# A change to a kernel

A Trainium2 kernel in raw Bass for eight cores. Each change is traced through the code before it is run; then its result is given, and at the end why.

## The inputs

From the reference program:

~~~python
kernel_name = 'mk_decoder_preln_d1_seqx_r4_9e0da5'
~~~

The reference program's inputs, by name, type and shape, before any split over the cores:

~~~text
x: float32 [32, 128, 256]
ctx_1024: float32 [32, 128, 256]
L0_attn_time_decay: float32 [256]
L0_attn_time_first: float32 [256]
L0_attn_time_mix_k: float32 [1, 1, 256]
L0_attn_time_mix_v: float32 [1, 1, 256]
L0_attn_time_mix_r: float32 [1, 1, 256]
L0_attn_W_key: float32 [256, 256]
L0_attn_W_value: float32 [256, 256]
L0_attn_W_receptance: float32 [256, 256]
L0_attn_W_output: float32 [256, 256]
L0_xattn_Wi: float32 [256, 256]
L0_xattn_bi: float32 [256]
L0_xattn_Wg: float32 [256, 256]
L0_xattn_bg: float32 [256]
L0_xattn_A: float32 [256, 256]
L0_xattn_Bm: float32 [256, 256]
L0_xattn_Wo: float32 [256, 256]
L0_xattn_bo: float32 [256]
L0_xattn_decay: float32 [1, 16, 1]
L0_ffn_w_gate: float32 [1024, 256]
L0_ffn_w_up: float32 [1024, 256]
L0_ffn_w_down: float32 [256, 1024]
~~~

## The kernel

This version passes the check below. Parts that the changes do not touch are left out, as marked.

~~~python
from collections import namedtuple
from contextlib import ExitStack
import concourse.bass as bass
from concourse import mybir
F32 = mybir.dt.float32
F16 = mybir.dt.float16
BF16 = mybir.dt.bfloat16
ALU = mybir.AluOpType
ACT = mybir.ActivationFunctionType
AX = mybir.AxisListType
CORES = 8
BATCH, T, D = 32, 128, 256
# ... lines 13 to 15 left out
H = D // P
# ... lines 17 to 26 left out
RATIO_MAX = 2.0 ** 64
PRE_SCALE = 64.0
STEPS = [32, 32, 32, 32]
NCH = len(STEPS)
SMAX = max(STEPS)
TOKMAX = SMAX * B
Chunk = namedtuple("Chunk", "c p steps n first end seg set")
def make_chunks():
    out, t, seen = [], 0, {}
    for c, s in enumerate(STEPS):
        k = seen.get(s, 0)
        seen[s] = k + 1
        out.append(Chunk(c, c % 2, s, s * B, t, t + s, s + 1, (s, k % 2)))
        t += s
    return out
CHUNKS = make_chunks()
# ... lines 43 to 60 stand in the diff
def ring_done(g):
    return 1 + RING_READY + sum(at <= g for at in RING_STEPS)
COLS = ["decay_rate", "first", "mix_k", "mix_v", "mix_r", "bi", "bg", "retain"]
def wait(eng, sem, value):
    if value > 0:
        eng.wait_ge(sem, value)
def run(step, start, pre, post, late, once, end):
    for piece, *part in start:
        piece(*part)
    for g in range(T):
        if step is not None:
            step(CHUNKS[[s.end > g for s in CHUNKS].index(True)], g)
        for at, piece, *part in once:
            if at == g:
                piece(*part)
        for s in CHUNKS[:-1]:
            for at, piece, *part in (late if s.c == NCH - 2 else post):
                if s.end + at == g:
                    piece(s, *part)
        for s in CHUNKS[1:]:
# ... lines 81 to 87 left out
def weight_pieces(piece, at, which=pieces(0, 1, 2)):
    assert len(at) == len(which)
    return [(g, piece, *mj) for g, mj in zip(at, which)]
SUM_START = pieces(0)
SUM_SCALAR = pieces(1, part=slice(0, 4)) + pieces(2, part=slice(0, 7))
SUM_VECTOR = pieces(1, part=slice(4, 8)) + pieces(2, part=slice(7, 8))
def decoder_layer(nc, x_d, ctx_d, cols_d, wk_d, wv_d, wr_d, wo_d, wi_d, wg_d, a_d, bm_d, wx_d,
                  bo_d, gate_d, up_d, down_d, out_d):
    with ExitStack() as ctx:
# ... lines 97 to 113 left out
        wk, wv, wr, wo, wi, wg, wx = (sb(n, [P, H, D]) for n in ("wk", "wv", "wr", "wo", "wi", "wg", "wx"))
# ... lines 115 to 126 left out
        warm = sb("warm", [P, WARM_N], F16)
        nhalf, eps = sb("nhalf", [P, 1]), sb("eps", [P, 1])
        magic, magic16, nmagic16 = (sb(n, [P, 1]) for n in ("magic", "magic16", "nmagic16"))
        wdec, nfirst, bgh = sb("wdec", [P, H]), sb("nfirst", [P, H]), sb("bgh", [P, H])
# ... lines 131 to 134 left out
        dec_seg = {n: sb(f"dec_seg{n}", [P, H, B, n + 1]) for n in sorted(set(STEPS))}
        kseg, vseg, oseg, aseg, bseg, bvseg, pseg, qseg = (
            {s: seg_tile(n, s) for s in SETS}
            for n in ("kseg", "vseg", "oseg", "aseg", "bseg", "bvseg", "pseg", "qseg"))
        taur1 = step_tile("taur1", FIRST.set)
        dif = [{s: step_tile(f"dif{i}", s) for s in SETS} for i in range(3)]
# ... lines 141 to 143 left out
        ret_dec = {n: sb(f"ret_dec{n}", [P, H, B, n + 1]) for n in sorted(set(STEPS))}
# ... lines 145 to 151 left out
        xk_now, xkT = (sb(n, [P, H, FIRST.n]) for n in ("xk_now", "xkT"))
# ... lines 153 to 168 left out
        ld_w = {n: sem(f"ld_{n}") for n in ("wk", "wv", "wr", "wo", "wi", "wg", "a", "bm", "wx")}
        ld_ffn = sems("ld_gate", "ld_up", "ld_down")
        zeroed, s_const, s_ident16, s_exp_w, s_cols, s_wdec, s_seg = sems(
            "zeroed", "s_const", "s_ident16", "s_exp_w", "s_cols", "s_wdec", "s_seg")
# ... lines 173 to 184 left out
        s_dif = sems("s_dif_decay", "s_dif_key", "s_dif_bonus")
        s_kvr = sems("s_k", "s_v", "s_r")
        s_o, s_exp, s_q, s_p, s_bv, carried_o = sems("s_o", "s_exp", "s_q", "s_p", "s_bv", "carried_o")
        carried_q, carried_p, carried_r = sems("carried_q", "carried_p", "carried_r")
        s_fq, s_den, s_rec, s_fp, s_num, s_numg, s_y = sems("s_fq", "s_den", "s_rec", "s_fp", "s_num", "s_numg", "s_y")
        pe_att, s_x2, s_x2bo, pe_xn2T = sems("pe_att", "s_x2", "s_x2bo", "pe_xn2T")
        s_csq, s_retr, s_ret, pe_inp, s_inp, pe_gate, s_tau, s_ginp = sems(
            "s_csq", "s_retr", "s_ret", "pe_inp", "s_inp", "pe_gate", "s_tau", "s_ginp")
        s_hi, s_lo, pe_rec, s_state = sems("s_hi", "s_lo", "pe_rec", "s_state")
        s_ring = sem("s_ring")
        s_taur1, s_silu = sems("s_taur1", "s_silu")
        pe_wx, s_x3, s_am3, s_amc, s_ramc, s_qs, s_xqm, pe_xqT, s_xqT = sems(
            "pe_wx", "s_x3", "s_am3", "s_amc", "s_ramc", "s_qs", "s_xqm", "pe_xqT", "s_xqT")
        pe_gu, s_th, s_eg, s_h, s_amh, s_amax, s_hmax, s_rmax, s_qh = sems(
            "pe_gu", "s_th", "s_eg", "s_h", "s_amh", "s_amax", "s_hmax", "s_rmax", "s_qh")
# ... lines 200 to 206 stand in the diff
            return t[:].rearrange("p h b t -> p (h b t)")
        def by_tb(t):
            return t.rearrange("p h b t -> p h t b")
        def tokens(t, s):
            return t[:, :, 0:s.n].rearrange("p h (t b) -> p h t b", b=B)
        def halves(ps, s):
            return ps[:, 0:H * s.n].rearrange("p (h n) -> p h n", h=H)
        def kvr_bank(s, i):
            return (ps_x, ps_f, ps_gu[0])[i] if s.c == 0 else ps_a
        def triples(first, n):
            a = first % RING * B * H * 3
            return ps_ring[:, a:a + n * B * H * 3].rearrange("p (b h i) -> p b h i", h=H, i=3)
        def spare_bank(g):
            return ps_rec[1 - CHUNKS[[s.end > g for s in CHUNKS].index(True)].p]
        def hidden_bank(s, u):
            return (*ps_gu, ps_a, ps_x)[u] if s is LAST else ps_gu[u % 2]
        def as_hbt(ps, s):
            return ps[:, 0:H * s.n].rearrange("p (h t b) -> p h b t", h=H, t=s.steps)
        def recs(chunks):
            return (len(REC_PARTS) - 1) * (chunks - 1) + 1 if chunks else 0
        def difference(eng, s, m):
            wait(eng, s_o, s.c + 1)
            before, now = hb(oseg[s.set][:, :, :, 0:s.steps]), hb(oseg[s.set][:, :, :, 1:s.seg])
            k = hb(kseg[s.set][:, :, :, 1:s.seg])
            a, b = ((before, now), (k, now), (before, k))[m]
            eng.tensor_tensor(hb(dif[m][s.set][:]), a, b, ALU.subtract).then_inc(s_dif[m], 1)
        def numerator(eng, s):
            wait(eng, s_fp, s.c + 1)
            eng.tensor_tensor(hb(num[s.set][:]), hb(fp[s.set][:]), hb(vseg[s.set][:, :, :, 1:s.seg]),
                               ALU.add).then_inc(s_num, 1)
        def weighted(eng, s):
            eng.tensor_tensor(hb(bvseg[s.set][:, :, :, 1:s.seg]), hb(bseg[s.set][:, :, :, 1:s.seg]),
                              hb(vseg[s.set][:, :, :, 1:s.seg]), ALU.mult).then_inc(s_bv, 1)
        def quotient(eng, s):
            wait(eng, s_numg, s.c + 1)
            wait(eng, s_rec, recs(s.c + 1))
            eng.tensor_tensor(tokens(yT[s.p], s), by_tb(numg[s.set][:]), by_tb(rec[s.set][:]),
                               ALU.mult).then_inc(s_y, 1)
        def normalise(eng, s, k, src, dst):
            n = s.n
            wait(eng, s_rs[k], s.c + 1)
            eng.tensor_scalar(dst, src, mv[k][s.p][0:n, 0:1], rs[k][s.p][0:n, 0:1], ALU.subtract, ALU.mult)\
                .then_inc(s_xn[k], 1)
        def norm1(eng, s):
            normalise(eng, s, 0, xin[0:s.n, s.c, :], xn1[s.p][0:s.n])
        def norm2(eng, s):
            normalise(eng, s, 1, x2[s.p][0:s.n], xn2[s.p][0:s.n])
        def gated_inp(eng, s):
            wait(eng, s_tau, s.c + 1)
            w = slice(0, s.n)
            eng.tensor_tensor(ginp[s.p][:, :, w], tau[s.p][:, :, w], inp[s.p][:, :, w], ALU.mult).then_inc(s_ginp, 1)
        def centre3(eng, s):
            wait(eng, s_mv[2], s.c + 1)
            eng.tensor_scalar(xc3[s.p][0:s.n], x3[s.p][0:s.n], mv[2][s.p][0:s.n, 0:1], None, ALU.subtract)\
                .then_inc(s_xn[2], 1)
        block = ctx.enter_context(nc.Block())
        @block.sync
        def _(sp):
            def load_x(s):
                sp.dma_start(xin[0:s.n, s.c, :], x_d[s.first * B:s.end * B]).then_inc(ld_x[s.c], 16)
            def weight(name, t, src):
# ... lines 268 to 275 stand in the diff
            weight("a", a32, a_d)
            weight("bm", ab, bm_d)
            sp.dma_start(bo[:], bo_d).then_inc(ld_bo, 16)
            weight("wi", wi, wi_d)
            weight("wg", wg, wg_d)
            for m, src in enumerate((gate_d, up_d, down_d)):
                sp.dma_start(w_in[:, m, :], src).then_inc(ld_ffn[m], 16)
            weight("wx", wx, wx_d)
            for s in CHUNKS[2:]:
                load_x(s)
            for s in CHUNKS:
                sp.wait_ge(s_out, s.c + 1)
                sp.dma_start(out_d[s.first * B:s.end * B], ot[s.p][0:s.n, :]).then_inc(stored[s.c], 16)
            for s in CHUNKS:
                sp.wait_ge(stored[s.c], 16)
        @block.gpsimd
        def _(pool):
# ... lines 293 to 299 left out
            first = CHUNKS[0].set
# ... lines 301 to 306 left out
            for k in SETS:
                pool.memset(aseg[k][:, :, :, 0:1], 0.0)
            pool.wait_ge(zeroed, 1)
            pool.affine_select(out=ident[:], in_=ident[:], compare_op=ALU.not_equal, fill=1.0, base=0,
                               pattern=[[-1, P]], channel_multiplier=1).then_inc(s_const, 1)
            pool.wait_ge(s_const, 1)
            pool.tensor_scalar(ident16[:], ident[:], 1.0, 0.0, ALU.mult, ALU.add).then_inc(s_ident16, 1)
            def on_pool(piece):
                return lambda s, *part: piece(pool, s, *part)
            def denominator(s):
                wait(pool, s_fq, s.c + 1)
                pool.tensor_scalar(hb(den[s.set][:]), hb(fq[s.set][:]), 2.0, 2.0, ALU.mult, ALU.add).then_inc(s_den, 1)
            def rstd(s, k):
                n = s.n
                wait(pool, s_mv[k], s.c + 1)
                pool.tensor_tensor(ve[k][s.p][0:n], mv[k][s.p][0:n, 1:2], eps[0:n], ALU.add).then_inc(s_ve[k], 1)
                wait(pool, s_ve[k], s.c + 1)
                pool.tensor_tensor(rs[k][s.p][0:n], ve[k][s.p][0:n], nhalf[0:n], ALU.pow).then_inc(s_rs[k], 1)
            def gate_scales(s):
# ... lines 326 to 329 left out
                pool.tensor_scalar(sgh[p][0:n], amc[p][0:n], w_127[0:n, 0:1], 2.0 if s is LAST else 1.0, ALU.mult,
                                   ALU.mult).then_inc(s_sgh, 1)
                wait(pool, s_sgh, s.c + 1)
                pool.tensor_scalar(hsc[p][0:n], amc[p][0:n], w_127[0:n, 1:2],
                                   1.0 if s is LAST else sgh[p][0:n, 0:1], ALU.mult, ALU.mult).then_inc(s_hsc, 1)
            def down_scale(s):
# ... lines 336 to 340 left out
            def mix_weights_r(now):
                if now:
                    pool.wait_ge(ld_small, 16)
                    pool.wait_ge(ld_w["wr"], 16)
# ... lines 345 to 347 left out
                for h in range(H):
                    share = cols[:, 4, h:h + 1] if now else unmix[:, 2, h:h + 1]
                    last = pool.tensor_scalar(dst[:, h], wr[:, h], share, 0.0, ALU.mult, ALU.add)
                last.then_inc(done, 1)
            def carry(s, t_from, t_to, ready, done):
# ... lines 353 to 355 left out
                pool.tensor_copy(hb(t_to[CHUNKS[s.c + 1].set][:, :, :, 0:1]),
                                 hb(t_from[s.set][:, :, :, s.steps:s.seg])).then_inc(done, 1)
            def weigh(s):
                wait(pool, s_exp, 3 * s.c + 2)
                wait(pool, s_kvr[1], s.c + 1)
                weighted(pool, s)
            def gate_y(s):
                wait(pool, s_taur1, s.c + 1)
                wait(pool, s_num, s.c + 1)
                pool.tensor_tensor(hb(numg[s.set][:]), hb(taur1[:]), hb(num[s.set][:]), ALU.mult).then_inc(s_numg, 1)
            def residual_bias(s):
# ... lines 367 to 369 left out
                pool.tensor_tensor(x2bo[0:s.n, s.c], x2[s.p][0:s.n], bo[0:s.n], ALU.add).then_inc(s_x2bo, 1)
            def ternary(m, j):
                pool.wait_ge(s_wclip, WPIECES * m + j + 1)
                w = slice(j * WP, (j + 1) * WP)
                pool.tensor_scalar(w_q[:, m, w], w_in[:, m, w], -MAGIC, 1.0, ALU.add, ALU.mult).then_inc(s_wq, 1)
            run(None, start=[
                (rstd, FIRST, 0), (mix_weights_r, True), (mix_weights_r, False), (rstd, SECOND, 0),
                (numerator, pool, FIRST), (gate_y, FIRST),
                (carry, FIRST, oseg, kseg, s_o, carried_o), (carry, FIRST, qseg, bseg, s_q, carried_q),
                (carry, FIRST, pseg, bvseg, s_p, carried_p), (rstd, FIRST, 1),
                (carry, FIRST, rseg, cseg, s_retr, carried_r),
            ], pre=[
                (-49, rstd, 0), (-30, on_pool(difference), 0), (-29, on_pool(difference), 1),
                (-28, on_pool(difference), 2), (-25, weigh), (-25, denominator), (-21, on_pool(numerator)),
                (-18, on_pool(quotient)), (-13, rstd, 1), (-5, carry, pseg, bvseg, s_p, carried_p), (-4, residual_bias),
                (-3, carry, qseg, bseg, s_q, carried_q), (-3, carry, oseg, kseg, s_o, carried_o),
# ... lines 386 to 398 stand in the diff
            def step(s, g):
                k = g - s.first
                wait(act, pe_rec, g + 1)
                if g == 0 or g in RING_STEPS:
                    act.wait_ge(s_ring, ring_done(g))
                if g == T - 1:
                    state = states[s.p][:, :, k * B:(k + 1) * B]
                else:
                    state = triples(g + 1, 1)[:, :, :, 2].rearrange("p b h -> p h b")
                act.activation(state, halves(ps_rec[s.p], s)[:, :, k * B:(k + 1) * B], ACT.Tanh,
                               scale=1.0 / PRE_SCALE).then_inc(s_state, 1)
            def mix_weights_now(i):
                act.wait_ge(ld_w[("wk", "wv")[i]], 16)
                for h in range(H):
                    last = act.activation(w_now[i][:, h], (wk, wv)[i][:, h], ACT.Copy, scale=cols[:, 2 + i, h:h + 1])
                last.then_inc(s_w_now[i], 1)
            def denominator(s):
                wait(act, s_fq, s.c + 1)
                act.activation(den[s.set][:], fq[s.set][:], ACT.Copy, scale=2.0, bias=2.0).then_inc(s_den, 1)
            def square_ctx(s):
                if s.c == 0:
                    act.wait_ge(ld_ctx, 16)
                act.activation(hb(cseg[s.set][:, :, :, 1:s.seg]), hb(cin[:, :, :, s.first:s.end]), ACT.Square)\
                    .then_inc(s_csq, 1)
            def evac_norm(s):
                wait(act, pe_xnT, s.c + 1)
                if s is FIRST:
                    act.activation(xnT[:, 0, B:B + s.end * B], halves(ps_a, s)[:, 0], ACT.Copy).then_inc(s_xnT_half, 1)
                    act.activation(xnT[:, 1, B:B + s.end * B], halves(ps_a, s)[:, 1], ACT.Copy).then_inc(s_xnT, 1)
                    return
                act.activation(xnT[:, :, B + s.first * B:B + s.end * B], halves(ps_a, s), ACT.Copy)\
                    .then_inc(s_xnT, 1)
            def evac_k(s):
                wait(act, pe_kvr[0], s.c + 1)
                act.activation(kseg[s.set][:, :, :, 1:s.seg], as_hbt(kvr_bank(s, 0), s), ACT.Copy).then_inc(s_kvr[0], 1)
            def evac_v(s):
                wait(act, pe_kvr[1], s.c + 1)
                act.activation(vseg[s.set][:, :, :, 1:s.seg], as_hbt(kvr_bank(s, 1), s), ACT.Copy).then_inc(s_kvr[1], 1)
            def evac_r(s):
                wait(act, pe_kvr[2], s.c + 1)
                act.activation(taur[s.set][:], as_hbt(kvr_bank(s, 2), s), ACT.Tanh, scale=0.5).then_inc(s_kvr[2], 1)
            def one_more(s):
# ... lines 441 to 449 stand in the diff
                last.then_inc(s_exp, 1)
            def exp_key(s):
                wait(act, s_dif[1], s.c + 1)
                act.activation(hb(bseg[s.set][:, :, :, 1:s.seg]), hb(dif[1][s.set][:]), ACT.Exp).then_inc(s_exp, 1)
            def exp_bonus(s):
                wait(act, s_dif[2], s.c + 1)
                for h in range(H):
                    last = act.activation(ratio[s.set][:, h], dif[2][s.set][:, h], ACT.Exp, bias=nfirst[:, h:h + 1])
                last.then_inc(s_exp, 1)
            def evac_inp(s):
                wait(act, pe_inp, s.c + 1)
                for h in range(H):
                    last = act.activation(inp[s.p][:, h, 0:s.n], halves(ps_x, s)[:, h], ACT.Identity,
                                          bias=cols[:, 5, h:h + 1])
                last.then_inc(s_inp, 1)
# ... lines 465 to 470 left out
            def weight_sum(m, j):
                act.wait_ge(ld_ffn[m], 16)
                k = (SUM_START + SUM_SCALAR).index((m, j))
# ... lines 474 to 489 left out
            def silu_tanh(s, u):
# ... lines 491 to 500 left out
                act.activation(eg_last[:, u], hidden_bank(s, u)[0:s.n, 0:UW], ACT.Silu, scale=sgh[s.p][0:s.n, 0:1])\
                    .then_inc(s_silu, 1)
            def take_silu_table():
                act.activation(idle[:], nhalf[:], ACT.Silu)
            def quantise_h(s, q):
                wait(act, s_qh, s.c + 1)
                wait(act, pe_hqT, HALVES * (s.c - 1) + q + 1)
                w = slice(q * INNER // HALVES, (q + 1) * INNER // HALVES)
                act.activation(hqm[0:s.n, w], hid[0:s.n, w], ACT.Identity, scale=qh[0:s.n, 0:1],
                               bias=magic16[0:s.n, 0:1]).then_inc(s_hq[q], 1)
            def evac_hq(s, q):
                k = NK // HALVES
                wait(act, pe_hqT, HALVES * s.c + q + 1)
                wait(act, pe_dn, s.c)
                act.activation(hqT[:, k * q:k * (q + 1), 0:s.n],
                               ps_gu[q][:, 0:k * s.n].rearrange("p (k n) -> p k n", k=k),
# ... lines 517 to 528 stand in the diff
                (26, silu_tanh, 3),
# ... lines 530 to 536 stand in the diff
        @block.vector
        def _(dve):
            dve.memset(warm[:], 0.0).then_inc(s_warm, 1)
            for n in dec_seg:
                dve.memset(dec_seg[n][:], 0.0)
            dve.memset(ones[:], 1.0).then_inc(s_seg, 1)
            for n in ret_dec:
                dve.memset(ret_dec[n][:], 0.0).then_inc(s_retdec, 1)
            dve.memset(triples(0, RING), 0.0).then_inc(s_ring, 1)
            dve.wait_ge(s_ident16, 1)
            for q in range(2):
                dve.memset(gs_hi[q][:, :, :, 0:1], -1.0)
            def step(s, g):
                if g == 0:
                    return
                q, k = g % 2, g - s.first
                wait(dve, s_state, g)
                dve.scalar_tensor_tensor(out=gs_hi[q][:, :, :, 2],
                                         in0=tau[s.p][:, :, k * B:(k + 1) * B].rearrange("p h b -> p b h"), scalar=1.0,
                                         in1=triples(g, 1)[:, :, :, 2], op0=ALU.add, op1=ALU.mult).then_inc(s_hi, 1)
                wait(dve, s_hi, g)
                dve.tensor_tensor_scan(gs_lo[q].rearrange("p b h i -> p (b h i)"),
                                       triples(g, 1).rearrange("p b h i -> p (b h i)"),
                                       gs_hi[q].rearrange("p b h i -> p (b h i)"), 0.0, ALU.mult, ALU.subtract)\
                    .then_inc(s_lo, 1)
            def fill(j):
                g = GROUP * j
                s = CHUNKS[[s.end > g for s in CHUNKS].index(True)]
# ... lines 565 to 568 left out
                dve.tensor_scalar(triples(g, GROUP)[:, :, :, 1].rearrange("p b h -> p h b"),
                                  tau[s.p][:, :, k:k + GROUP * B], 1.0, None, ALU.add).then_inc(s_ring, 1)
            def keep(first, last):
                s = CHUNKS[[s.end >= first for s in CHUNKS].index(True)]
# ... lines 573 to 576 left out
            def keep_group(j):
                g = GROUP * j
                keep(g + (g in [0] + [s.end for s in CHUNKS]), g + GROUP - 1)
            def constants():
                dve.wait_ge(ld_small, 16)
                dve.wait_ge(s_seg, 1)
# ... lines 583 to 585 left out
                dve.tensor_scalar(wdec[:], wdec[:], -1.0, None, ALU.mult).then_inc(s_wdec, 1)
                dve.wait_ge(s_wdec, 1)
                for n in dec_seg:
                    for h in range(H):
                        dve.tensor_scalar(dec_seg[n][:, h, :, 1:], dec_seg[n][:, h, :, 1:], wdec[:, h:h + 1], None,
                                          ALU.add)
                    last = dve.memset(dec_seg[n][:, :, :, 0:1], NEG)
                last.then_inc(s_seg, 1)
            def retention_decay():
                dve.wait_ge(s_retdec, len(ret_dec))
                for n in ret_dec:
                    for h in range(H):
                        last = dve.tensor_scalar(ret_dec[n][:, h, :, 1:], ret_dec[n][:, h, :, 1:], cols[:, 7, h:h + 1],
                                                 None, ALU.add)
                last.then_inc(s_seg, 1)
            def retention(s):
                wait(dve, s_csq, s.c + 1)
                wait(dve, carried_r, s.c)
                if s.c == 0:
                    dve.wait_ge(s_seg, 3)
                dve.tensor_tensor_scan(flat(rseg[s.set]), flat(ret_dec[s.steps]), flat(cseg[s.set]), 0.0,
                                       ALU.mult, ALU.add).then_inc(s_retr, 1)
            def recurrence_weights(part):
                if part == 0:
                    dve.wait_ge(ld_w["a"], 16)
                    dve.wait_ge(ld_w["bm"], 16)
                    dve.scalar_tensor_tensor(out=ab[:], in0=a32[:], scalar=0.5, in1=ab[:], op0=ALU.mult, op1=ALU.add)\
# ... lines 613 to 620 left out
                else:
                    dve.wait_ge(s_ahi, 1)
                    dve.scalar_tensor_tensor(out=a_lo[:], in0=an[:], scalar=-1.0, in1=a_hi[:], op0=ALU.mult,
                                             op1=ALU.subtract).then_inc(s_alo, 1)
            def weight_sum(m, j):
                dve.wait_ge(ld_ffn[m], 16)
                dve.tensor_reduce(w_sum[:, m, j:j + 1], w_in[:, m, j * WP:(j + 1) * WP], AX.X, ALU.add,
                                  apply_absolute_value=True).then_inc(s_wsum_vector, 1)
            def weight_totals(m0, m1):
                dve.wait_ge(s_wsum, len([m for m, _ in SUM_START + SUM_SCALAR if m < m1]))
                dve.wait_ge(s_wsum_vector, len([m for m, _ in SUM_VECTOR if m < m1]))
                dve.tensor_reduce(w_tot[:, m0:m1], w_sum[:, m0:m1, :], AX.X, ALU.add).then_inc(s_wpart, 1)
            def weight_scales(m0, m1):
# ... lines 634 to 641 left out
                dve.reciprocal(w_rec[:, m0:m1], w_mean[:, m0:m1]).then_inc(s_wscale, 1)
# ... lines 643 to 651 left out
            def on_dve(piece):
                return lambda s: piece(dve, s)
            def stats1(s):
                wait(dve, ld_x[s.c], 16)
                stats(s, 0, xin[0:s.n, s.c, :])
            def unmixed():
                dve.wait_ge(ld_small, 16)
                dve.tensor_scalar(unmix[:], cols[:, 2:5, :], -1.0, 1.0, ALU.mult, ALU.add).then_inc(s_unmix, 1)
            def mix_keys(s):
                dve.wait_ge(s_unmix, 1)
                for h in range(H):
                    dve.wait_ge((s_xnT_half, s_xnT)[h], 1)
                    dve.tensor_scalar(xk_now[:, h], xnT[:, h, B:B + s.n], cols[:, 2, h:h + 1], None, ALU.mult)\
                        .then_inc(s_xk_now, 1)
                    dve.wait_ge(s_xk_now, h + 1)
                    dve.scalar_tensor_tensor(out=xkT[:, h], in0=xnT[:, h, 0:s.n], scalar=unmix[:, 0, h:h + 1],
                                             in1=xk_now[:, h], op0=ALU.mult, op1=ALU.add).then_inc(s_xkT, 1)
            def weigh(s):
                wait(dve, s_exp, 3 * s.c + 2)
                wait(dve, s_kvr[1], s.c + 1)
                weighted(dve, s)
            def mix_weights_before(i):
                dve.wait_ge(s_unmix, 1)
                dve.wait_ge(ld_w[("wk", "wv")[i]], 16)
                for h in range(H):
                    last = dve.tensor_scalar(w_before[i][:, h], (wk, wv)[i][:, h], unmix[:, i, h:h + 1], None, ALU.mult)
                last.then_inc(s_w_before[i], 1)
            def scan_max(s):
                if s.c == 0:
                    dve.wait_ge(s_seg, 3)
                wait(dve, s_kvr[0], s.c + 1)
# ... lines 683 to 688 stand in the diff
                dve.tensor_tensor_scan(flat(qseg[s.set]), flat(aseg[s.set]), flat(bseg[s.set]), 0.0,
                                       ALU.mult, ALU.add).then_inc(s_q, 1)
            def scan_p(s):
                wait(dve, s_bv, s.c + 1)
                wait(dve, carried_p, s.c)
                dve.tensor_tensor_scan(flat(pseg[s.set]), flat(aseg[s.set]), flat(bvseg[s.set]), 0.0,
                                       ALU.mult, ALU.add).then_inc(s_p, 1)
            def bonus_q(s):
                wait(dve, s_exp, 3 * s.c + 3)
                wait(dve, s_q, s.c + 1)
                dve.scalar_tensor_tensor(out=hb(fq[s.set][:]), in0=hb(ratio[s.set][:]), scalar=RATIO_MAX,
                                         in1=hb(qseg[s.set][:, :, :, 0:s.steps]), op0=ALU.min, op1=ALU.mult)\
                    .then_inc(s_fq, 1)
            def bonus_p(s):
                wait(dve, s_p, s.c + 1)
                dve.scalar_tensor_tensor(out=hb(fp[s.set][:]), in0=hb(ratio[s.set][:]), scalar=RATIO_MAX,
                                         in1=hb(pseg[s.set][:, :, :, 0:s.steps]), op0=ALU.min, op1=ALU.mult)\
                    .then_inc(s_fp, 1)
            def reciprocal(s, j):
                wait(dve, s_den, s.c + 1)
                a, b = REC_PARTS[j:j + 2] if s.c else (REC_PARTS[0], REC_PARTS[-1])
                w = slice(*(H * B * s.steps * i // REC_PARTS[-1] for i in (a, b)))
                dve.reciprocal(flat(rec[s.set])[:, w], flat(den[s.set])[:, w])\
                    .then_inc(s_rec, 1)
            def gate_y(s):
                wait(dve, s_kvr[2], s.c + 1)
                wait(dve, s_num, s.c + 1)
                dve.scalar_tensor_tensor(out=hb(numg[s.set][:]), in0=hb(taur[s.set][:]), scalar=1.0,
                                         in1=hb(num[s.set][:]), op0=ALU.add, op1=ALU.mult).then_inc(s_numg, 1)
            def residual1(s):
                wait(dve, pe_att, s.c + 1)
                wait(dve, s_x2bo, s.c - 1)
                dve.tensor_tensor(x2[s.p][0:s.n], xin[0:s.n, s.c, :], ps_x[0:s.n, 0:D], ALU.add).then_inc(s_x2, 1)
            def stats2(s):
                wait(dve, s_x2, s.c + 1)
                stats(s, 1, x2[s.p][0:s.n])
            def retained(s):
                wait(dve, pe_xn2T, s.c + 1)
                wait(dve, s_retr, s.c + 1)
                dve.tensor_tensor(tokens(ret[s.p], s),
                                  ps_x[:, 0:H * s.n].rearrange("p (h t b) -> p h t b", h=H, b=B),
                                  by_tb(rseg[s.set][:, :, :, 1:s.seg]), ALU.mult).then_inc(s_ret, 1)
            def residual2(s):
                wait(dve, pe_wx, s.c + 1)
                wait(dve, s_x2bo, s.c + 1)
                dve.tensor_tensor(x3[s.p][0:s.n], ps_f[0:s.n, 0:D], x2bo[0:s.n, s.c], ALU.add).then_inc(s_x3, 1)
# ... lines 735 to 741 left out
            def scales3(s):
# ... lines 743 to 748 left out
                dve.reciprocal(ramc[p][0:n], amc[p][0:n]).then_inc(s_ramc, 1)
# ... lines 750 to 752 left out
            def quantise_x(s):
                wait(dve, s_qs, s.c + 1)
                dve.tensor_scalar(xqm[s.p][0:s.n], xc3[s.p][0:s.n], qs[s.p][0:s.n, 0:1], MAGIC16, ALU.mult, ALU.add)\
                    .then_inc(s_xqm, 1)
            def gate_silu(s, u):
                wait(dve, s_th, UNITS * s.c + u + 1)
                wait(dve, s_h, UNITS * s.c + u - 1)
                dve.scalar_tensor_tensor(out=eg[u % 2][0:s.n], in0=th[u % 2][0:s.n], scalar=1.0,
                                         in1=hidden_bank(s, u)[0:s.n, 0:UW], op0=ALU.add, op1=ALU.mult)\
                    .then_inc(s_eg, 1)
            def hidden(s, u):
# ... lines 764 to 772 left out
            def hidden_max(s, u):
# ... lines 774 to 779 left out
            def hidden_scales(s):
# ... lines 781 to 786 left out
                dve.reciprocal(rmax[0:n], hmax[s.p][0:n]).then_inc(s_rmax, 1)
# ... lines 788 to 792 left out
            def residual3(s):
# ... lines 794 to 797 left out
                dve.scalar_tensor_tensor(out=ot[s.p][0:s.n], in0=ps_x[0:s.n, 0:D], scalar=dq[s.p][0:s.n, 0:1],
                                         in1=x3[s.p][0:s.n], op0=ALU.mult, op1=ALU.add).then_inc(s_out, 1)
            def quantise_h1(s):
                q = HALVES - 1
                wait(dve, s_qh, s.c + 1)
                wait(dve, pe_hqT, HALVES * s.c)
                w = slice(q * INNER // HALVES, (q + 1) * INNER // HALVES)
                dve.tensor_scalar(hqm[0:s.n, w], hid[0:s.n, w], qh[0:s.n, 0:1], MAGIC16, ALU.mult, ALU.add)\
                    .then_inc(s_hq[q], 1)
            def evac_hq1(s):
                q, k = HALVES - 1, NK // HALVES
                wait(dve, pe_hqT, HALVES * (s.c + 1))
                wait(dve, pe_dn, s.c)
                dve.tensor_scalar(hqT[:, k * q:k * (q + 1), 0:s.n],
                                  ps_gu[q][:, 0:k * s.n].rearrange("p (k n) -> p k n", k=k), -MAGIC16, None, ALU.add)\
# ... lines 813 to 844 stand in the diff
                + [(s.end, keep, s.end, s.end) for s in CHUNKS[:-1]]
                + weight_pieces(weight_sum, SUM_AT_VECTOR, SUM_VECTOR) + weight_pieces(clip_weights, CLIP_AT), end=[
                (residual2, LAST), (stats3, LAST), (centre3, dve, LAST), (absmax3, LAST), (scales3, LAST),
                (quantise_x, LAST), (hidden_last, LAST, 0), (hidden_last, LAST, 1), (hidden_max, LAST, 0),
                (hidden_last, LAST, 2), (hidden_max, LAST, 1), (hidden_last, LAST, 3), (hidden_max, LAST, 2),
                (hidden_max, LAST, 3),
                (hidden_scales, LAST), (quantise_h1, LAST), (evac_hq1, LAST), (residual3, LAST)])
        @block.tensor
        def _(pe):
            pe.wait_ge(s_warm, 1)
            def keep_warm(n, spare=ps_rec[1], add=False):
                for a in range(0, n, WARM_N):
                    w = min(WARM_N, n - a)
                    pe.matmul(spare[:, 0:w], warm[:, 0:P], warm[:, 0:w], start=not add, stop=True,
                              skip_group_check=add)
# ... lines 860 to 892 left out
            def norm1_T(s):
                wait(pe, s_xn[0], s.c + 1)
                wait(pe, *((s_xnT, 1) if s is SECOND else (s_kvr[2], s.c)))
                transposes(ps_a, xn1[s.p], s).then_inc(pe_xnT, 1)
            def mixed_keys(s, k):
                if k == 0:
                    pe.wait_ge(ld_w["wk"], 16)
                wait(pe, s_xkT, k + 1)
                for m in range(H):
                    last = pe.matmul(halves(kvr_bank(s, 0), s)[:, m], wk[:, k, m * P:(m + 1) * P], xkT[:, k],
# ... lines 903 to 918 left out
            def att_out(s, k):
                if k == 0:
                    if s.c == 0:
                        pe.wait_ge(ld_w["wo"], 16)
# ... lines 923 to 929 left out
            def norm2_T(s):
                wait(pe, s_xn[1], s.c + 1)
                transposes(ps_x, xn2[s.p], s).then_inc(pe_xn2T, 1)
            def inp_mm(s, m):
                if m == 0:
                    if s.c == 0:
                        pe.wait_ge(ld_w["wi"], 16)
# ... lines 937 to 940 left out
            def gate_mm(s, m):
                if m == 0:
                    if s.c == 0:
                        pe.wait_ge(ld_w["wg"], 16)
# ... lines 945 to 948 left out
            def preactivation(s, gated, m):
                if m == 0:
# ... lines 951 to 954 left out
                    else:
                        wait(pe, s_state, CHUNKS[s.c - 1].first)
# ... lines 957 to 960 left out
                if s is FIRST and gated and m == H - 1:
                    last.then_inc(pe_rec, 1)
            def state_out(s, k):
                if k == 0:
                    if s.c == 0:
                        pe.wait_ge(ld_w["wx"], 16)
                    if s is LAST:
# ... lines 968 to 982 left out
            def gate_up(s, u):
# ... lines 984 to 990 left out
                elif s is not LAST:
# ... lines 992 to 998 left out
            def hidden_T(s, q):
# ... lines 1000 to 1005 left out
            def down(s, q):
                if q == 0:
# ... lines 1008 to 1010 left out
                    if s is LAST:
# ... lines 1012 to 1015 left out
                                     start=(k == 0), stop=(k == NK - 1))
                if q == HALVES - 1:
                    last.then_inc(pe_dn, 1)
            pre = [
                (-47, norm1_T),
                (-45, kvr, 0, 0, False), (-44, kvr, 0, 0, True), (-43, kvr, 0, 1, False), (-42, kvr, 0, 1, True),
                (-29, kvr, 1, 0, False), (-28, kvr, 1, 0, True), (-27, kvr, 1, 1, False), (-26, kvr, 1, 1, True),
                (-24, kvr, 2, 0, False), (-23, kvr, 2, 0, True), (-22, kvr, 2, 1, False), (-21, kvr, 2, 1, True),
                (-17, att_out, 0), (-16, att_out, 1), (-11, norm2_T), (-9, inp_mm, 0), (-8, inp_mm, 1),
                (-6, gate_mm, 0), (-5, gate_mm, 1), (-4, preactivation, 0, 0), (-3, preactivation, 0, 1),
                (-2, preactivation, 1, 0), (-1, preactivation, 1, 1),
            ]
            post = [
                (0, state_out, 0), (1, state_out, 1), (10, xq_T), (13, gate_up, 0), (14, gate_up, 1),
                (18, gate_up, 2), (25, gate_up, 3), (34, hidden_T, 0), (34, hidden_T, 1), (39, down, 0),
                (44, down, 1),
# ... lines 1032 to 1039 stand in the diff
            columns = {norm1_T: 4 * H * P, kvr: 4 * H * P, att_out: 4 * D, norm2_T: 4 * H * P, inp_mm: 4 * H * P,
                       gate_mm: 4 * H * P, preactivation: 4 * H * P, state_out: 4 * D, xq_T: H * P,
                       gate_up: 2 * H * UW, weight_total: 4 * P, hidden_T: INNER // HALVES,
                       down: INNER // HALVES // P * D}
            placed = [(s.first + at, columns[piece]) for s in CHUNKS[1:] for at, piece, *_ in pre]
            placed += [(s.end + at, columns[piece]) for s in CHUNKS[:-1]
                       for at, piece, *_ in (late if s.c == NCH - 2 else post)]
            weight_sums = [(14, weight_total, 0, 2), (17, weight_total, 2, 3)]
            placed += [(at, columns[piece]) for at, piece, *_ in weight_sums]
            once = list(weight_sums)
            for g in range(T):
                missing = BUSY - sum(n for at, n in placed if at == g)
                if missing > 0:
                    once.append((g, keep_warm, missing, spare_bank(g),
# ... lines 1054 to 1062 stand in the diff
            ], pre=pre, post=post, late=late, once=once, end=[
                (state_out, LAST, 0), (state_out, LAST, 1), (keep_warm, 12 * WARM_N, ps_rec[0]), (xq_T, LAST),
                (keep_warm, 2 * WARM_N, ps_rec[0]), (gate_up, LAST, 0), (gate_up, LAST, 1), (gate_up, LAST, 2), (gate_up, LAST, 3),
                (keep_warm, 19 * WARM_N, ps_rec[0]), (hidden_T, LAST, 0), (hidden_T, LAST, 1), (keep_warm, 2 * WARM_N, ps_rec[0]),
                (down, LAST, 0), (down, LAST, 1)])
def kernel(**inputs):
    import numpy as np
    import concourse.bacc as bacc
    from concourse.bass_utils import run_bass_kernel_spmd
    get = {k: np.asarray(v) for k, v in inputs.items()}
    a_, x_, f_ = "L0_attn_", "L0_xattn_", "L0_ffn_"
    def half_cols(a):
        return a.reshape(H, P).T
    def by_rows(a):
        return a.T.reshape(-1, P, a.shape[0]).transpose(1, 0, 2)
    cols = [get[a_ + "time_decay"], get[a_ + "time_first"], get[a_ + "time_mix_k"], get[a_ + "time_mix_v"],
            get[a_ + "time_mix_r"], get[x_ + "bi"], get[x_ + "bg"],
            np.repeat(get[x_ + "decay"].reshape(-1), D // get[x_ + "decay"].size)]
    shared = {
        "cols": np.stack([half_cols(c.reshape(-1)) for c in cols], axis=1),
        "wk": by_rows(get[a_ + "W_key"]), "wv": by_rows(get[a_ + "W_value"]),
# ... lines 1084 to 1088 left out
        "down": by_rows(get[f_ + "w_down"]).reshape(P, -1),
# ... lines 1090 to 1099 left out
    names = ["x", "ctx", "cols", "wk", "wv", "wr", "wo", "wi", "wg", "a", "bm", "wx", "bo", "gate", "up", "down"]
# ... lines 1101 to 1106 left out
~~~

## The check

Each version is built for the chip and then run in the instruction-level simulator with its race detector on. The run must end, and the outputs must be finite and agree with the reference within bounds. A version can fail by a data race, a semaphore race, a deadlock, NaN or inf, wrong values, a read of memory that it has not written, or a refusal by the build. The simulator fills memory that was never written with NaN and refuses most reads of bytes that still belong to an earlier tile.

## Change 1, to the kernel above

~~~diff
--- before.py
+++ after.py
@@ -43,18 +43,20 @@
 FIRST, SECOND, LAST = CHUNKS[0], CHUNKS[1], CHUNKS[-1]
 SETS = sorted({s.set for s in CHUNKS})
 SUM_AT = [1, 2, 4, 6, 7, 8, 9, 10, 11, 12, 13]
-SUM_AT_VECTOR = [2, 3, 4, 5, 8]
+SUM_AT_VECTOR = [0, 2, 3, 6, 7]
 ROUND_AT = [17, 18, 19, 20, 21, 22, 23, 24, 26, 27, 29, 30, 31, 32, 33, 34, 36, 38, 39, 40, 42, 45, 52, 54]
-CLIP_AT = [21, 21, 23, 23, 24, 24, 25, 26, 28, 29, 31, 31, 32, 36, 36, 36, 38, 47, 47, 47, 56, 56, 57, 57]
-TERNARY_AT = [22, 23, 24, 25, 26, 27, 28, 29, 30, 31, 32, 33, 40, 41, 42, 43, 45, 50, 51, 52, 57, 58, 59, 60]
+CLIP_AT = [19, 19, 21, 21, 23, 23, 24, 25, 27, 28, 30, 31, 32, 34, 38, 39, 47, 47, 55, 56, 57, 57, 58, 58]
+TERNARY_AT = [20, 21, 22, 23, 24, 25, 26, 27, 29, 30, 32, 33, 37, 38, 41, 42, 50, 51, 56, 57, 58, 59, 60, 61]
 WARM_N = 512
 BUSY = 1400
 RING, GROUP = 16, 8
 GROUPS = T // GROUP
+FILL_AHEAD = [1, 2, 1, 2]
+KEEP_AFTER = [7, 7, 9, 7]
 def fill_step(j):
-    return GROUP * j - 2
+    return GROUP * j - FILL_AHEAD[j % 4]
 def keep_step(j):
-    return GROUP * j + GROUP - 1
+    return GROUP * j + KEEP_AFTER[j % 4]
 RING_READY = 1
 RING_STEPS = sorted([fill_step(j) for j in range(RING_READY, GROUPS)] + [keep_step(j) for j in range(GROUPS)]
                     + [s.end for s in CHUNKS[:-1]])
@@ -200,7 +202,7 @@
         pe_hqT, pe_dn, s_out = sems("pe_hqT", "pe_dn", "s_out")
         HALVES = 2
         s_hq, s_hqT = ([sem(f"{n}{q}") for q in range(HALVES)] for n in ("s_hq", "s_hqT"))
-        REC_PARTS = [0, 1, 2, 5, 8]
+        REC_PARTS = [0, 1, 4, 7, 8]
         def hb(t):
             return t.rearrange("p h b t -> p (h b) t")
         def flat(t):
@@ -268,8 +270,9 @@
                 sp.dma_start(t[:], src).then_inc(ld_w[name], 16)
             load_x(CHUNKS[0])
             sp.dma_start(cols[:], cols_d).then_inc(ld_small, 16)
+            weight("wk", wk, wk_d)
+            load_x(CHUNKS[1])
             weight("wv", wv, wv_d)
-            load_x(CHUNKS[1])
             weight("wr", wr, wr_d)
             sp.dma_start(cin[:], ctx_d).then_inc(ld_ctx, 16)
             weight("wo", wo, wo_d)
@@ -386,13 +389,12 @@
                 (-3, carry, rseg, cseg, s_retr, carried_r),
                 (-3, on_pool(gated_inp)),
             ], post=[(5, on_pool(centre3)), (6, rstd, 2), (9, gate_scales), (32, down_scale)],
-                late=[(5, on_pool(centre3)), (6, rstd, 2), (9, gate_scales), (26, down_scale)],
+                late=[(5, on_pool(centre3)), (6, rstd, 2), (9, gate_scales), (28, down_scale)],
                 once=[(4, residual_bias, FIRST)]
                 + weight_pieces(ternary, TERNARY_AT),
                 end=[(rstd, LAST, 2), (gate_scales, LAST), (down_scale, LAST)])
         @block.scalar
         def _(act):
-            act.dma_start(wk[:], wk_d).then_inc(ld_w["wk"], 16)
             act.wait_ge(ld_small, 16)
             act.activation(wdec[:], cols[:, 0, :], ACT.Exp).then_inc(s_exp_w, 1)
             act.wait_ge(s_ident16, 1)
@@ -441,9 +443,10 @@
                 wait(act, s_kvr[2], s.c + 1)
                 act.activation(taur1[:], taur[s.set][:], ACT.Copy, bias=1.0).then_inc(s_taur1, 1)
             def exp_decay(s):
-                if s.c == 0:
-                    act.wait_ge(s_wdec, 1)
                 wait(act, s_dif[0], s.c + 1)
+                if s is FIRST:
+                    act.activation(hb(aseg[s.set][:, :, :, 1:s.seg]), hb(dif[0][s.set][:]), ACT.Exp).then_inc(s_exp, 1)
+                    return
                 for h in range(H):
                     last = act.activation(aseg[s.set][:, h, :, 1:s.seg], dif[0][s.set][:, h], ACT.Exp,
                                           bias=wdec[:, h:h + 1])
@@ -517,12 +520,13 @@
                                ACT.Identity, bias=nmagic16[:, 0:1]).then_inc(s_hqT[q], 1)
             run(step, start=[
                 (evac_norm, FIRST), (mix_weights_now, 1), (mix_weights_now, 0), (evac_k, FIRST),
-                (exp_decay, FIRST), (exp_key, FIRST), (exp_bonus, FIRST), (evac_v, FIRST), (denominator, FIRST),
-                (evac_norm, SECOND), (evac_r, FIRST), (one_more, FIRST), (square_ctx, FIRST),
-            ] + [(weight_sum, *mj) for mj in SUM_START] + [
+                (exp_key, FIRST), (exp_decay, FIRST), (exp_bonus, FIRST), (evac_v, FIRST), (denominator, FIRST),
+                (evac_r, FIRST), (one_more, FIRST), (square_ctx, FIRST),
+            ] + [(weight_sum, *mj) for mj in SUM_START[:2]] + [(evac_norm, SECOND)]
+                + [(weight_sum, *mj) for mj in SUM_START[2:]] + [
                 (evac_k, SECOND), (evac_inp, FIRST), (evac_gate, FIRST),
             ], pre=[
-                (-47, evac_norm), (-33, evac_k), (-20, square_ctx), (-29, exp_decay), (-28, exp_key), (-27, exp_bonus), (-26, evac_v),
+                (-47, evac_norm), (-33, evac_k), (-30, square_ctx), (-29, exp_decay), (-28, exp_key), (-27, exp_bonus), (-26, evac_v),
                 (-21, evac_r), (-7, evac_inp), (-4, evac_gate),
             ], post=[
                 (9, quantise_x), (11, evac_xq), (14, silu_tanh, 0), (15, silu_tanh, 1), (19, silu_tanh, 2),
@@ -530,7 +534,7 @@
                 (32, quantise_h, 0), (33, quantise_h, 1), (34, evac_hq, 0), (39, evac_hq, 1),
             ], late=[
                 (9, quantise_x), (11, evac_xq), (14, silu_tanh, 0), (15, silu_tanh, 1), (19, silu_tanh, 2),
-                (20, silu_tanh, 3), (26, quantise_h, 0), (27, quantise_h, 1), (28, evac_hq, 0), (29, evac_hq, 1),
+                (20, silu_tanh, 3), (28, quantise_h, 0), (28, quantise_h, 1), (29, evac_hq, 0), (30, evac_hq, 1),
             ], once=weight_pieces(weight_sum, SUM_AT, SUM_SCALAR) + weight_pieces(round_weights, ROUND_AT), end=[
                 (take_silu_table,), (evac_xq, LAST), (silu, LAST, 0), (silu, LAST, 1), (silu, LAST, 2), (silu, LAST, 3),
                 (quantise_h, LAST, 0), (evac_hq, LAST, 0)])
@@ -683,6 +687,13 @@
                 wait(dve, carried_o, s.c)
                 dve.tensor_tensor_scan(flat(oseg[s.set]), flat(dec_seg[s.steps]), flat(kseg[s.set]), 0.0,
                                        ALU.add, ALU.max).then_inc(s_o, 1)
+            def decay_difference(s):
+                wait(dve, s_o, s.c + 1)
+                for h in range(H):
+                    last = dve.scalar_tensor_tensor(out=dif[0][s.set][:, h], in0=oseg[s.set][:, h, :, 0:s.steps],
+                                                    scalar=wdec[:, h:h + 1], in1=oseg[s.set][:, h, :, 1:s.seg],
+                                                    op0=ALU.add, op1=ALU.subtract)
+                last.then_inc(s_dif[0], 1)
             def scan_q(s):
                 wait(dve, s_exp, 3 * s.c + 2)
                 wait(dve, carried_q, s.c)
@@ -813,32 +824,30 @@
                     .then_inc(s_hqT[q], 1)
             run(step, start=[
                 (stats1, FIRST), (unmixed,), (norm1, dve, FIRST), (constants,),
-                (mix_keys, FIRST), (mix_weights_before, 1), (mix_weights_before, 0),
-                (retention_decay,), (stats1, SECOND), (scan_max, FIRST),
-                (difference, dve, FIRST, 0), (difference, dve, FIRST, 1), (difference, dve, FIRST, 2),
-                (norm1, dve, SECOND), (scan_q, FIRST), (bonus_q, FIRST), (weigh, FIRST), (scan_p, FIRST),
-                (bonus_p, FIRST),
-                (reciprocal, FIRST, 0), (quotient, dve, FIRST), (retention, FIRST), (residual1, FIRST),
-                (stats2, FIRST), (norm2, dve, FIRST), (retained, FIRST), (recurrence_weights, 0),
-                (recurrence_weights, 1), (recurrence_weights, 2), (recurrence_weights, 3), (gated_inp, dve, FIRST),
-                (fill, 0),
+                (mix_keys, FIRST), (stats1, SECOND), (mix_weights_before, 1), (mix_weights_before, 0),
+                (scan_max, FIRST), (difference, dve, FIRST, 1), (decay_difference, FIRST), (difference, dve, FIRST, 2),
+                (scan_q, FIRST), (bonus_q, FIRST), (weigh, FIRST), (scan_p, FIRST), (bonus_p, FIRST),
+                (reciprocal, FIRST, 0), (quotient, dve, FIRST), (norm1, dve, SECOND), (retention_decay,),
+                (residual1, FIRST), (stats2, FIRST), (retention, FIRST), (norm2, dve, FIRST), (retained, FIRST),
+                (recurrence_weights, 0), (recurrence_weights, 1), (recurrence_weights, 2), (recurrence_weights, 3),
+                (gated_inp, dve, FIRST), (fill, 0),
             ], pre=[
-                (-50, stats1), (-48, on_dve(norm1)), (-31, scan_max), (-26, scan_q), (-25, bonus_q), (-23, scan_p),
-                (-23, reciprocal, 0), (-22, bonus_p), (-22, reciprocal, 1), (-21, reciprocal, 2),
-                (-20, reciprocal, 3), (-19, gate_y), (-17, retention),
+                (-50, stats1), (-48, on_dve(norm1)), (-31, scan_max), (-28, retention), (-27, scan_q),
+                (-26, bonus_q), (-23, scan_p), (-22, bonus_p), (-22, reciprocal, 0), (-21, reciprocal, 1),
+                (-20, reciprocal, 2), (-19, reciprocal, 3), (-19, gate_y),
                 (-15, residual1), (-14, stats2), (-12, on_dve(norm2)), (-10, retained),
             ], post=[
                 (2, residual2), (3, stats3), (7, absmax3), (8, scales3),
                 (16, gate_silu, 0), (17, hidden, 0), (19, gate_silu, 1), (19, hidden_max, 0), (20, hidden, 1),
-                (21, hidden_max, 1), (21, gate_silu, 2), (22, hidden, 2), (23, hidden_max, 2), (28, gate_silu, 3),
-                (29, hidden, 3), (30, hidden_max, 3), (31, hidden_scales), (46, residual3),
+                (21, hidden_max, 1), (21, gate_silu, 2), (23, hidden, 2), (24, hidden_max, 2), (27, gate_silu, 3),
+                (28, hidden, 3), (29, hidden_max, 3), (30, hidden_scales), (47, residual3),
             ], late=[
                 (2, residual2), (3, stats3), (7, absmax3), (8, scales3),
-                (16, gate_silu, 0), (17, hidden, 0), (17, gate_silu, 1), (18, hidden, 1), (19, hidden_max, 0),
-                (20, hidden_max, 1), (21, gate_silu, 2), (22, hidden, 2), (22, gate_silu, 3), (23, hidden, 3),
-                (23, hidden_max, 2), (24, hidden_max, 3), (25, hidden_scales), (31, residual3),
+                (16, gate_silu, 0), (17, hidden, 0), (18, gate_silu, 1), (19, hidden, 1), (20, hidden_max, 0),
+                (20, hidden_max, 1), (21, gate_silu, 2), (23, hidden, 2), (24, gate_silu, 3), (25, hidden, 3),
+                (26, hidden_max, 2), (26, hidden_max, 3), (27, hidden_scales), (31, residual3),
             ], once=[
-                (8, weight_totals, 0, 2), (15, weight_scales, 0, 2),
+                (9, weight_totals, 0, 2), (15, weight_scales, 0, 2),
                 (15, weight_totals, 2, 3), (19, weight_scales, 2, 3)]
                 + [(fill_step(j), fill, j) for j in range(RING_READY, GROUPS)]
                 + [(keep_step(j), keep_group, j) for j in range(GROUPS)]
@@ -1032,8 +1041,8 @@
             ]
             late = [
                 (0, state_out, 0), (1, state_out, 1), (10, xq_T), (13, gate_up, 0), (14, gate_up, 1),
-                (18, gate_up, 2), (19, gate_up, 3), (27, hidden_T, 0), (28, hidden_T, 1), (29, down, 0),
-                (30, down, 1),
+                (18, gate_up, 2), (19, gate_up, 3), (29, hidden_T, 0), (30, hidden_T, 1), (30, down, 0),
+                (31, down, 1),
             ]
             def all_kvr(s, i):
                 return [(kvr, s, i, m, before) for m in range(H) for before in (False, True)]
@@ -1054,9 +1063,8 @@
                                  any(s.first - 5 <= g < s.first for s in CHUNKS[1:])))
             run(step, start=[(norm1_T, FIRST)]
                 + [(mixed_keys, FIRST, 0), (mixed_keys, FIRST, 1)] + all_kvr(FIRST, 1) + all_kvr(FIRST, 2)
-                + [(norm1_T, SECOND), (keep_warm, 2 * WARM_N)] + all_kvr(SECOND, 0)
-                + [(keep_warm, 4 * WARM_N), (att_out, FIRST, 0), (att_out, FIRST, 1),
-                (keep_warm, 6 * WARM_N), (norm2_T, FIRST), (keep_warm, 2 * WARM_N), (inp_mm, FIRST, 0),
+                + [(keep_warm, 8 * WARM_N), (att_out, FIRST, 0), (att_out, FIRST, 1), (norm1_T, SECOND),
+                (keep_warm, WARM_N)] + all_kvr(SECOND, 0) + [(norm2_T, FIRST), (keep_warm, 2 * WARM_N), (inp_mm, FIRST, 0),
                 (inp_mm, FIRST, 1), (keep_warm, WARM_N), (gate_mm, FIRST, 0), (gate_mm, FIRST, 1),
                 (preactivation, FIRST, 0, 0), (preactivation, FIRST, 0, 1),
                 (preactivation, FIRST, 1, 0), (preactivation, FIRST, 1, 1),
~~~

### Trace

1. The diff, hunk by hunk.
 - Constants: new SUM_AT_VECTOR, CLIP_AT and TERNARY_AT; fill_step and keep_step now use FILL_AHEAD and KEEP_AFTER, which touches the PSUM ring `ps_ring`, `s_ring` and RING_STEPS.
 - REC_PARTS becomes [0, 1, 4, 7, 8]: slices of `rec` and `den`, and counts of `s_rec`.
 - Sync: `weight("wk", ...)` joins the sync queue, with `load_x(CHUNKS[1])` between wk and wv.
 - Pool: late down_scale moves from 26 to 28.
 - Scalar: the wk DMA goes away. exp_decay loses its `s_wdec` wait and gains a FIRST branch without the bias. The start list is reordered (exp_key before exp_decay, evac_norm SECOND later); square_ctx moves to -30; the late quantise_h and evac_hq move.
 - Vector: a new `decay_difference` writes `dif[0]` and increments `s_dif[0]`. The start list is reordered, including `retention_decay`; the pre, post and late steps move, and weight_totals moves to 9.
 - PE: the late steps move; in the start list norm1_T SECOND and kvr SECOND move behind att_out FIRST.

2. The wk load. The removed line is `act.dma_start(wk[:], wk_d).then_inc(ld_w["wk"], 16)`. The new call reaches `sp.dma_start(t[:], src).then_inc(ld_w[name], 16)`. It is still one increment of 16 on the same semaphore. The readers `act.wait_ge(ld_w[("wk", "wv")[i]], 16)`, DVE's mix_weights_before and PE's mixed_keys all still wait for 16. Nothing in front of it on the sync queue waits. This closes.

3. `decay_difference`. It reads `wdec` as a pointer scalar and `oseg`. Was `wdec` negated before that? In `constants` DVE executes `dve.wait_ge(s_wdec, 1)` after the multiply by -1.0, and constants precedes it in the start list, so the read is ordered. The value is before + wdec - now, and FIRST's Exp takes it without a bias; the old form was Exp((before - now) + wdec). The algebra is the same. Both tensor inputs are SBUF tiles over all P partitions, so they share a start quadrant.

4. The removed `act.wait_ge(s_wdec, 1)`. For c = 1 ACT reads `wdec` as a bias. Can that read come before the negation? ACT has by then passed `wait(act, s_dif[0], 1)` for FIRST, which decay_difference increments on DVE after DVE itself waited on `s_wdec`. The chain orders the read, so this closes.

5. Exp counts. FIRST now runs exp_key (count 1), exp_decay (2), exp_bonus (3). scan_q and weigh wait for 2, which covers both aseg and bseg in either order; bonus_q waits for 3. DVE supplies `s_dif[1]` before `s_dif[0]`, matching ACT's new order. This closes.

6. REC_PARTS. There are still four parts, so `recs(c + 1)` is 1 for c = 0 and 4 more per later chunk: 1, 5, 9, 13. The parts 0-1, 1-4, 4-7 and 7-8 cover all eighths, and each pre list has reciprocal 0 to 3. This closes.

7. DVE's start list, run by hand with semaphore values. STEPS is [32, 32, 32, 32], so `dec_seg` and `ret_dec` have one entry each.
 - Block head: `dve.memset(ones[:], 1.0).then_inc(s_seg, 1)` gives s_seg = 1; `s_retdec` reaches 1.
 - stats1 FIRST, unmixed, norm1 FIRST.
 - constants: `dve.wait_ge(s_seg, 1)` is met, and `last.then_inc(s_seg, 1)` after the loop gives s_seg = 2.
 - mix_keys FIRST, stats1 SECOND, mix_weights_before 1 and 0: none of their printed lines increments s_seg.
 - scan_max FIRST: `if s.c == 0:` then `dve.wait_ge(s_seg, 3)`.
 Where does the third increment come from? The printed source is `retention_decay`, whose final `last.then_inc(s_seg, 1)` follows the ret_dec adds. The old list had `(retention_decay,), (stats1, SECOND), (scan_max, FIRST)`. The new list has it behind `(norm1, dve, SECOND)`, after scan_max, the differences, scan_q and quotient. The DVE hunk inside scan_max begins below the wait, so the 3 stays.

8. Could another source lift s_seg to 3? Printed increments of s_seg are the ones memset, constants and retention_decay: 1 + 1 + 1 = 3. retention's own `dve.wait_ge(s_seg, 3)` guards `ret_dec`, which needs the retention_decay increment to be the third. Lines 583 to 585 inside constants, and some Pool lines, are left out; a further increment there would have let retention's wait pass without `ret_dec` being finished, so the printed meaning of 3 is "all three DVE pieces". The Trainium skill's VectorE and TensorE pages call the Vector queue strict FIFO, and a wait on that queue holds what follows. retention_decay is behind the wait on the same queue, so DVE stands at s_seg = 2 waiting for 3.

9. What the stop holds up. `s_o` stays 0, so no `s_dif` arrives and ACT stops at exp_key. Pool stops at numerator, waiting for `s_fp`. PE finishes FIRST's kvr work and stops in att_out, which needs the quotient. Sync waits for `s_out` 1. No engine can release DVE.

10. The remaining places. PE's new order, att_out FIRST then norm1_T SECOND, fits DVE's quotient then norm1 SECOND, and ACT's evac_norm SECOND comes after one_more, which gate_y needs; no second cycle shows there. FILL_AHEAD and KEEP_AFTER feed RING_STEPS through the same functions, so `ring_done` recounts; whether keep at GROUP * j + 9 meets a refill of its 16-step ring slots (fill of j + 2 at earliest GROUP * j + 14) is settled by the ring length: 9 is before 14. The late moves keep hidden_scales (27) before quantise (28), hidden_T (29, 30) and down (30, 31).

11. Weighing. Most of the reorder is consistent, and the dropped `s_wdec` wait is covered by the `s_dif[0]` chain. The DVE queue's wait for s_seg = 3 ahead of the only printed third increment is certain on every schedule and comes early, before the first scan. The forecast is a stop with all engines waiting. What would overturn it is an s_seg increment in an unprinted line, which retention's wait makes unlikely.

Verdict before the run: it deadlocks (chance of passing: 4 in 100).

### Result

The version deadlocked.

~~~text
DeadlockException: Deadlock detected!
simulate(): machine quiescent with 26 timeline(s) still parked — deadlock:
  core 0 I-122: parked on SemWait { wait: SyncWait { sync_type: semaphore, id: 196, ant_name: Some("s_fp"), wait_mode: sem_ge_imm, wait_value: Some(1), wait_reg: None }, receive_overhead_ns: 35 }
  core 0 I-2086: parked on SemWait { wait: SyncWait { sync_type: semaphore, id: 199, ant_name: Some("s_y"), wait_mode: sem_ge_imm, wait_value: Some(1), wait_reg: None }, receive_overhead_ns: 29 }
  core 0 I-350: parked on SemWait { wait: SyncWait { sync_type: semaphore, id: 179, ant_name: Some("s_dif_key"), wait_mode: sem_ge_imm, wait_value: Some(1), wait_reg: None }, receive_overhead_ns: 8 }
[cut]
~~~

## Trying a fix

Step 7 found the fault: `scan_max` waits for `s_seg` 3 ahead of `retention_decay`. DVE's line is cut. I-122, I-350 and I-2086, waiting for 1 on `s_fp`, `s_dif_key` and `s_y`, are the stopped Pool, ACT and PE of step 9. `scan_max` needs only `dec_seg`, complete at 2.

~~~diff
--- before.py
+++ after.py
@@ -683,5 +683,5 @@
             def scan_max(s):
                 if s.c == 0:
-                    dve.wait_ge(s_seg, 3)
+                    dve.wait_ge(s_seg, 2)
                 wait(dve, s_kvr[0], s.c + 1)
                 wait(dve, carried_o, s.c)
~~~

The first scan now waits for the `ones` memset and `constants`, both ahead of it on the queue, so `dec_seg` is complete. The third increment is issued after this wait and cannot race with it; `retention` still waits for 3, behind `retention_decay`. The delayed placement is kept. The risk is a second fault that the early stop hid, in the moved late steps, the ring steps or a left-out wait; the printed counts show none. Chance of passing: 86 in 100.

The patched version passed the check.

The run confirms that a count of 2 lets the first scan start and that the changed kernel then ends with correct values; the patched version was not run on a chip. The patch cures the fault, adds no order and gives up no part of the change. Moving `(retention_decay,)` back ahead of `scan_max` would also serve, but would undo that move. That I-2086 is PE's wait rests on left-out lines of `att_out`, so it is only likely.

## Why change 1 failed

The deciding rule is from the code: a wait may not stand on one queue ahead of the sole supplier of its last count. Before the change the start list had `(retention_decay,), (stats1, SECOND), (scan_max, FIRST)`, so a wait for more than the scan's data needs did no harm. A chip would hang too; the Trainium skill's page on debugging hangs lists unsatisfiable semaphore waits as a cause.

The trace in hindsight. The forecast of the trace was right, and by the real cause. Step 7 decided it, and its count of three increments holds.

Step 8 has one misplaced citation: "VectorE and TensorE pages call the Vector queue strict FIFO". The strict FIFO wording stands in the TensorE and PSUM pages; the page on DVE scalar operands says one in-order queue. The conclusion holds.

Steps 8 and 11 left open an increment in an unprinted line; the deadlock, together with the pass of a patch that changes only this count, settles that none lifts `s_seg` in time. Step 10 named no second fault, and the patched version's pass showed none.

To carry over. When pieces of one engine are reordered and any of them increments a semaphore on which the same queue waits, recount, for each such wait, how many increments now stand ahead of it, and add those that other engines can make without anything behind the wait. Then check which of them the waiting instruction's data really needs.
